# Two attention layers, each feeding top-two expert routing, with layer norms

A Trainium2 kernel in raw Bass, and a series of changes to it. Each change is traced through the code, then its result is given.

Each of two layers runs attention over 16 batches as a software pipeline of stages, with per-batch buffers rotating through `RING` = 3 slots. It then routes every token to two of eight experts through the DRAM buffers `xs` and `ys`, and works through 39 expert tiles in `SLOTS` = 3 slots. The tensor engine builds scores, weighted sums and expert products in PSUM. The scalar, vector and Pool engines normalise, choose experts, evacuate and scatter, and the sync queue moves most of the data. Every engine has its own instruction stream, and named semaphores with running counts order all work between engines and, where needed, within one.

## The inputs

The reference program's inputs, by name, type and shape:

~~~text
L0_attn_a_x: float32 [16, 256, 128]
L0_attn_a_w_qkv: float32 [128, 384]
L0_attn_a_w_out: float32 [128, 128]
L0_attn_a_head_scales: float32 [8]
L0_attn_b_Wq: float32 [128, 128]
L0_attn_b_Wk: float32 [128, 128]
L0_attn_b_Wv: float32 [128, 128]
L0_ffn_Wr: float32 [8, 128]
L0_ffn_br: float32 [8]
L0_ffn_W1: float32 [8, 512, 128]
L0_ffn_b1: float32 [8, 512]
L0_ffn_W2: float32 [8, 128, 512]
L0_ffn_b2: float32 [8, 128]
L0_ffn_gamma: float32 [128]
L0_ffn_beta: float32 [128]
~~~

## The kernel

This version passes the check below. Parts that the changes do not touch are left out, as marked.

~~~python
from contextlib import ExitStack
import numpy as np
import concourse.bass as bass
from concourse import mybir
F32 = mybir.dt.float32
BF16 = mybir.dt.bfloat16
I32 = mybir.dt.int32
U32 = mybir.dt.uint32
ACT = mybir.ActivationFunctionType
ALU = mybir.AluOpType
AX = mybir.AxisListType
P = 128
B = 16
T = 256
QC = T // P
NT = B * QC
F = 512
FC = F // P
E = 8
TILE = 256
NJ = (2 * B * T + E * (TILE - 1)) // TILE
SLOTS = 3
WCOLS = F + FC * P + FC + P
EPS = 1e-5
MASKED = -1.0e30
PIPE = 8
RING = 3
REGION = B * T + TILE
SPARE = NJ - 2 * B * T // TILE
ROW = P + 4
LC = 4
LAST_CHUNKS = NT // LC
PAIRS = 2 * B * T
COMBINE, NORM, PROJECT, STACK, MAXIMA, EXPS, LAST = range(7)
OUTPUT, ROUTE, SEND = (7, 6), (8, 7), 8
STAGES = 9
FIRST = 3
STAGES_OF = (PIPE, PIPE + 1)
assert NJ % SLOTS == 0
BANK = [dict(mxT=0, oT=1, lnT=0, tT=0, qk=1, lg=0, v=0, onT=0, pr=0, rank=0),
        dict(mxT=0, lnT=0, v=0, qk=1, tT=0, lg=0, oT=0, oT2=1, rank=1)]
LAYERS = [
# ... lines 43 to 51 left out
    def __init__(self, i, a, c):
        self.i, self.a, self.c = i, a, c
    def __add__(self, n):
        return At(self.i, self.a, self.c + n)
    def __sub__(self, n):
        return At(self.i, self.a, self.c - n)
    def __mul__(self, n):
        return At(self.i, self.a * n, self.c * n)
    def __floordiv__(self, n):
        assert self.a % n == 0
        return At(self.i, self.a // n, self.c // n)
    __radd__, __rmul__ = __add__, __mul__
class Waiting:
    def __init__(self, engine, semaphore):
        self.engine, self.semaphore = engine, semaphore
    def wait_ge(self, name, n, apart=False):
        if isinstance(n, At):
            assert n.c >= 1, (name, n.a, n.c)
            n = val(n)
            if apart:
                n = self.engine.to_reg(n)
                self.engine.wait_ge(self.semaphore("consts_made"), 1)
            self.engine.wait_ge(self.semaphore(name), n)
        elif n > 0:
            self.engine.wait_ge(self.semaphore(name), n)
def val(n):
    if not isinstance(n, At):
        return n
    return n.i * n.a + n.c if n.c else n.i * n.a
def ds(n, size):
    return bass.ds(val(n), size)
def score_banks(layer, g):
    heads = [4 * g + j for j in range(4)]
    if layer["causal"]:
        return [("wide", heads[0:2]), ("wide", heads[2:4]), ("narrow", heads)]
    return [(c, heads[2 * i:2 * i + 2]) for c in range(QC) for i in range(2)]
def build(nc, x_in, w_a, w_o, wq_t, w_b, hs_in, wr, br, wall, gamma, beta, consts, counts, id_in, pads, out):
    with ExitStack() as ctx:
        def sb(name, shape, dt=F32):
            return ctx.enter_context(nc.sbuf_tensor(name, shape, dt))
        def pb(name):
            return ctx.enter_context(nc.psum_tensor(name, [P, 512], F32))
        scr = [nc.dram_tensor(f"scr{i}", (2, 3, P, T), BF16).ap() for i in range(RING)]
        xs = nc.dram_tensor("xs", (E * REGION + SPARE * TILE, ROW), F32).ap()
        ys = nc.dram_tensor("ys", (PAIRS + (E + SPARE) * TILE, P), F32).ap()
        x = sb("x", [P, NT + 1, P])
        cst = sb("cst", [P, 5, P])
        cnt = sb("cnt", [P, 2 * E + NJ])
        identb = sb("identb", [P, P], BF16)
        halfm = sb("halfm", [P, 2, QC])
        minusb = sb("minusb", [P, P], BF16)
        maskm_n = sb("maskm_n", [P, 4, P], BF16)
        maske_n = sb("maske_n", [P, 4, P], BF16)
        earlier = sb("earlier", [P, P], BF16)
        onesb = sb("onesb", [P, P], BF16)
        ids = sb("ids", [P, NT, 2], I32)
        wqkv = [sb(f"wqkv{i}", [P, 3, P]) for i in range(2)]
        wo = sb("wo", [P, P])
        wqt = sb("wqt", [P, P])
        hs = sb("hs_sb", [P, 1])
        geo = sb("geo", [P, P])
        geo_in = sb("geo_in", [P, 1])
        wrs = sb("wrs", [P, E])
        brs = sb("brs", [P, QC, E])
        gam = sb("gam", [P, QC, P])
        bet = sb("bet", [P, QC, P])
        ident, iota8, iotaj = cst[:, 0, :], cnt[:, 0:E], cnt[:, 2 * E:2 * E + NJ]
        first_row = cnt[:, E:2 * E]
        ln = sb("ln", [P, RING, QC, P])
        stats = sb("stats", [P, 3, QC, 6])
        mv = sb("mv", [P, 3, RING, QC, 2])
        rstd = sb("rstd", [P, 3, RING, QC, 2])
        lnT = sb("lnT", [P, RING, T])
        parts = sb("parts", [P, RING, 2, 3, T], BF16)
        vaug = sb("vaug", [P, RING, QC, 16, 32])
        qst = sb("qst", [P, RING, 16, T], BF16)
        kst = sb("kst", [P, RING, 16, T], BF16)
        mx = sb("mx", [P, RING, 32])
        mparts = sb("mparts", [32, RING, 2, P], BF16)
        prob = sb("prob", [P, 2, 4, 512])
        oT = sb("oT", [P, RING, 4, T])
        rden = sb("rden", [P, QC, 16])
        on = sb("on", [P, RING, QC, P])
        onT = sb("onT", [P, RING, T])
        row = sb("row", [P, RING, QC, 2, ROW])
        tT = sb("tT", [P, RING, T])
        lg = sb("lg", [P, RING, QC, E])
        mx8 = sb("mx8", [P, RING, QC, 8])
        ix8 = sb("ix8", [P, RING, QC, 8], U32)
        ixf = sb("ixf", [P, QC, 2])
        oh = sb("oh", [P, QC, 2, E])
        ohb = sb("ohb", [P, RING, QC, E], BF16)
        place = sb("place", [P, QC, E])
# ... lines 145 to 162 left out
        wsl = sb("wsl", [P, SLOTS, WCOLS])
        xt = sb("xt", [P, SLOTS, QC, ROW])
        idw = sb("idw", [P, SLOTS, QC, 2])
        xf = sb("xf", [P, SLOTS, QC, P])
        xT = prob[:, 1, :, :].rearrange("p k (a t) -> p (k a) t", a=2)[:, 0:SLOTS, :]
        hT = prob[:, 0, 0:FC // 2, :].rearrange("p k (a t) -> p (k a) t", a=2)
        ysum = sb("ysum", [P, SLOTS, QC, P])
        yt = sb("yt", [P, SLOTS, QC, P])
        yg = sb("yg", [P, RING, 2, QC, P])
        r = sb("r", [P, RING, QC, P])
        l_stat = sb("l_stat", [P, LAST_CHUNKS, LC, 6])
        l_mv = sb("l_mv", [P, LAST_CHUNKS, LC, 2])
        l_rs = sb("l_rs", [P, LAST_CHUNKS, LC, 2])
        y_q = qst[:, :, :, :].rearrange("p s h t -> p (s h t)").bitcast(F32)\
            .rearrange("p (g k c d) -> p g k c d", k=2, c=LC, d=P)
        y_k = kst[:, :, :, :].rearrange("p s h t -> p (s h t)").bitcast(F32)
        rl = y_k[:, 0:NT * P].rearrange("p (g c d) -> p g c d", c=LC, d=P)
        y_k = y_k[:, NT * P:].rearrange("p (g k c d) -> p g k c d", k=2, c=LC, d=P)
        n_q = y_q.shape[1]
        yl = [y_q[:, g] if g < n_q else y_k[:, g - n_q] for g in range(LAST_CHUNKS)]
        pS = [pb("score0"), pb("score1")]
        pM = [pb("max0"), pb("max1")]
        pO = [pb("attn0"), pb("attn1")]
        pX = [pb("misc0"), pb("misc1")]
        pH = [pS[0], pS[1], pM[0], pM[1]]
        pXT, pY = pO[0], pO[1]
        sems = {}
        def s_(name):
            if name not in sems:
                sems[name] = ctx.enter_context(nc.semaphore(name))
            return sems[name]
        for name in """consts_in x_in proj_in weights_in consts_made geo_made filled vaug_zero wq_ps wq_made ones_set spare_in
            c_sum c_add c_stats1 c_stats c_eps c_rstd c_bias c_norm c_gam c_bet c_x
            n_stats1 n_stats n_eps n_rstd n_bias ln_ready lnT_ps lnT_sb qk_ps part1 less1 part2 less2 part3 v_ps v_sb
            max_ps max_read mxT_ps m_hi m_lo exp_ps exp_done av_done o_sb oT_ps rden_done on_done onT_ps onT_sb
            pr_ps x_ready t_stats1 t_stats t_eps t_rstd t_bias t_ready tT_ps tT_sb lg_ps lg_done mx8_done ix8_done
            ixf_done diff e_done oh_done ohb_done den_done w0_done w1_done rank_ps place_done rank_read pick_done
            placed_done index_done id_done chain tiles_known pads_in xT_ps xT_sb idw_done h_ps h_act h_dve y_ps
            ysum_sb xf_done yt_sb out_w flags_set x_bet l_add l_stats1 l_stats l_eps l_rstd l_bias l_norm l_gam
            l_x""".split():
            s_(name)
        for i in range(LAST_CHUNKS):
            s_(f"l_in{i}")
        for name in "y_in scr_w st_in m_in t_cp scat w_in xt_in y_out".split():
            for i in range(RING):
                s_(f"{name}{i}")
        block = ctx.enter_context(nc.Block())
        def steps(eng, stages, step):
            for s in range(stages):
                step(s, s, [k for k in range(stages) if 0 <= s - k < B])
            with eng.engine.Fori(0, (B - stages) // RING) as i:
                for u in range(RING):
                    step(At(i, RING, stages + u), stages + u, list(range(stages)))
            for s in range(after_loop(stages), B + stages - 1):
                step(s, s, [k for k in range(stages) if 0 <= s - k < B])
        def after_loop(stages):
            return B - (B - stages) % RING
        def attention_steps(eng, li, step):
            early = 1 - li
            steps(eng, STAGES_OF[li], lambda s, m, on_: step(s + early, m + early, [k + early for k in on_]))
        def nth(b, slot, li):
            return (b - slot) // RING + 1 + li * len(range(slot, B, RING))
        def sent(b, slot, li):
            return nth(b, slot, li) * 64
        def tok(b):
            return ds(b * QC, QC)
        def tile_of(a, b, c):
            return a[:, ds(b * QC + c, 1), :].rearrange("p a d -> p (a d)")
        CN, LN, TN = 0, 1, 2
        def dve_stats(src, which, slot):
            for c in range(QC):
                ins = nc.vector.bn_stats(stats[:, which, c, :], src(c))
            return ins
        def dve_mean_var(which, slot):
            for c in range(QC):
                ins = nc.vector.bn_aggr(mv[:, which, slot, c, :], stats[:, which, c, :])
            return ins
        def dve_eps(dve, which, pre, v, slot):
            dve.wait_ge(pre + "_stats", v)
            nc.vector.tensor_scalar(rstd[:, which, slot, :, 0], mv[:, which, slot, :, 1], EPS, None, ALU.add)\
                .then_inc(s_(pre + "_eps"), 1)
# ... lines 244 to 248 left out
        def dve_bias(dve, which, pre, v, slot):
            dve.wait_ge(pre + "_rstd", v)
            nc.vector.scalar_tensor_tensor(out=rstd[:, which, slot, :, 0], in0=mv[:, which, slot, :, 0], scalar=-1.0,
                                           in1=rstd[:, which, slot, :, 1], op0=ALU.mult, op1=ALU.mult)\
                .then_inc(s_(pre + "_bias"), 1)
        def act_normalise(act, src, dst, which, pre, v, slot):
            act.wait_ge(pre + "_bias", v)
            for c in range(QC):
                ins = nc.scalar.activation(dst(c), src(c), ACT.Identity, bias=rstd[:, which, slot, c, 0:1],
                                           scale=rstd[:, which, slot, c, 1:2])
            return ins
# ... lines 260 to 275 left out
        def early(li, s, on_):
            return li and COMBINE in on_ and MAXIMA not in on_
        def scale(eng, ops, b, slot):
            eng.wait_ge("c_norm", b + 1)
            ops.tensor_tensor(r[:, slot, :, :], r[:, slot, :, :], gam[:, :, :], ALU.mult)\
                .then_inc(s_("c_gam"), 1)
# ... lines 282 to 287 left out
        def counts_of(li):
            L0 = LAYERS[0]
            return B * L0["groups"] * L0["banks"] * li, B * L0["groups"] * li, 2 * B * li
        def names(li, s, m):
            b = [s - k for k in range(STAGES)]
            return b, [(m - k) % RING for k in range(STAGES)], [n + (B * li + 1) for n in b]
        def both_norms(li, b, V, on_):
            which = ([CN] if COMBINE in on_ and li else []) + ([LN] if NORM in on_ else [])
            return which and slice(which[0], which[-1] + 1), V[0] if li else V[1]
        def misc(li, name, n, rows=P, at=0):
            return pX[BANK[li][name]][0:rows, at:at + n]
        def act_attention(act, li):
            L = LAYERS[li]
            H, hd, G, NB = L["H"], L["hd"], L["groups"], L["banks"]
            e0, g0, o0 = counts_of(li)
            OUT, RTE = OUTPUT[li], ROUTE[li]
# ... lines 304 to 409 left out
        def stacked(b, slot, li):
            n = [16 * L["stacks"] for L in LAYERS]
            return nth(b, slot, 0) * n[li] + len(range(slot, B, RING)) * li * n[0]
        def key_rows(slot, L, j, of, n):
            src = scr[slot][1][j:j + of].rearrange("s (r h) t -> (s r) (h t)", h=L["H"])
            return src.unsqueeze(1).to_broadcast([of * L["hd"], n, L["H"] * T]) if n > 1 else src
        def query_rows(slot, L, n):
            return scr[slot][0][0:n].rearrange("s (r h) t -> r s (h t)", h=L["H"])
        def sp_attention(sp, li):
            L = LAYERS[li]
            H, hd, G, NB = L["H"], L["hd"], L["groups"], L["banks"]
            e0, g0, _ = counts_of(li)
            OUT, RTE = OUTPUT[li], ROUTE[li]
            def step(s, m, on_):
# ... lines 424 to 431 left out
                if STACK in on_:
# ... lines 433 to 435 left out
                    if isinstance(s, int) and s < STACK + RING:
                        sp.wait_ge("ones_set", 2 + li)
                    at = 0
                    for j, of, n in L["with_key"]:
                        rows = n * hd
                        dst = kst[at:at + of * rows, i3, 0:H, :].rearrange("p h t -> p (h t)")
                        nc.sync.dma_start(dst, key_rows(i3, L, j, of, n)).then_inc(s_(f"st_in{i3}"), 16)
                        for _ in range(of):
                            dst = qst[at:at + rows, i3, 0:H, :].rearrange("p h t -> p (h t)")
                            nc.sync.dma_start(dst, query_rows(i3, L, n)).then_inc(s_(f"st_in{i3}"), 16)
                            at += rows
                if RTE in on_:
# ... lines 448 to 452 left out
                    sp.wait_ge("part3", V[2], apart=True)
                    if not isinstance(s, int) or b[2] >= RING:
                        sp.wait_ge(f"st_in{i2}", stacked(b[2] - RING, i2, li), apart=True)
                    nc.sync.dma_start(scr[i2].rearrange("a s p t -> p (a s) t"),
                                 parts[:, i2, :, :, :].rearrange("p a s t -> p (a s) t"))\
                        .then_inc(s_(f"scr_w{i2}"), 16)
            attention_steps(sp, li, step)
        def pe_attention(pe, li):
            L = LAYERS[li]
            H, hd, G, NB, R = L["H"], L["hd"], L["groups"], L["banks"], L["rows"]
            e0, g0, o0 = counts_of(li)
            OUT, RTE = OUTPUT[li], ROUTE[li]
            def mask(dst, m):
                nc.tensor.matmul(dst, identb[:, :], m, start=True, stop=False, skip_group_check=True)
            def step(s, m, on_):
                b, sl, V = names(li, s, m)
                if li == 0 and isinstance(s, int) and s == MAXIMA:
                    pe.wait_ge("ones_set", 2)
                    pe.wait_ge("consts_made", 1)
                def count(k, back=0):
                    n = b[k] - back + (B * li + 1)
                    return min(n, B * (li + 1)) if isinstance(n, int) else n
                def exp_bank(st, g, k):
                    if st not in on_:
                        return
                    c, heads = score_banks(L, g)[k]
                    pe.wait_ge("exp_done", e0 + (b[st] * G + g) * NB + k - 1)
                    if k == 0 and g == 0:
                        pe.wait_ge(f"m_in{sl[st]}", nth(b[st], sl[st], li) * 32)
                    dst = pS[(g * NB + k) % 2]
                    if c == "wide":
                        mask(dst[:, :].rearrange("p (a w) -> p a w", a=2)[:, :, 0:P], maske_n[:, 0:2, :])
                        kc, q0, w = 0, 0, T
                    elif c == "narrow":
                        mask(dst[:, :], maske_n[:, :, :].rearrange("p a q -> p (a q)"))
                        kc, q0, w = 1, P, P
                    else:
                        kc, q0, w = c, 0, T
                    for i, h in enumerate(heads):
                        mm = nc.tensor.matmul(dst[:, i * w:(i + 1) * w],
                                              kst[0:R + 2, sl[st], h, kc * P:(kc + 1) * P],
                                              qst[0:R + 2, sl[st], h, q0:q0 + w],
                                              start=not L["causal"], stop=True, skip_group_check=True)
                    mm.then_inc(s_("exp_ps"), 1)
                def max_bank(g, k):
                    if MAXIMA not in on_:
                        return
                    c, heads = score_banks(L, g)[k]
                    pe.wait_ge("max_read", e0 + (b[4] * G + g) * NB + k - 1)
                    if k == 0 and g == 0:
                        pe.wait_ge(f"st_in{sl[4]}", stacked(b[4], sl[4], li))
                    dst = pM[(g * NB + k) % 2]
                    if c == "wide":
                        mask(dst[:, :].rearrange("p (a w) -> p a w", a=2)[:, :, P:T], maskm_n[:, 0:2, :])
                        qc, w = 1, T
                    elif c == "narrow":
                        mask(dst[:, :], maskm_n[:, :, :].rearrange("p a q -> p (a q)"))
                        qc, w = 0, P
                    else:
                        qc, w = c, T
                    for i, h in enumerate(heads):
                        mm = nc.tensor.matmul(dst[:, i * w:(i + 1) * w], qst[0:R, sl[4], h, qc * P:(qc + 1) * P],
                                              kst[0:R, sl[4], h, 0:w],
                                              start=not L["causal"], stop=True, skip_group_check=True)
                    mm.then_inc(s_("max_ps"), 1)
                def banks(g, k):
                    max_bank(g, k)
                    if g == 0:
                        exp_bank(LAST, G - 1, k)
                    else:
                        exp_bank(EXPS, g - 1, k)
                def weigh(st, g, kc):
                    if st not in on_:
                        return
                    bank, lo = (g, 0) if G == 2 else (g // 2, g % 2 * T)
                    if kc == 0:
                        pe.wait_ge("exp_done", e0 + (b[st] * G + g + 1) * NB)
                        if g == 0:
                            pe.wait_ge("v_sb", V[st])
                        if lo == 0:
                            pe.wait_ge("o_sb", o0 + (b[st] - 1) * 2 + bank + 1)
                    for j in range(4):
                        at, src = lo, prob[:, g % 2]
                        if not L["causal"]:
                            rhs = src[:, 2 * kc + j // 2, (j % 2) * T:(j % 2 + 1) * T]
# ... lines 538 to 642 left out
                if li == 0:
# ... lines 644 to 666 left out
                    if OUT in on_:
                        if isinstance(s, int):
                            pe.wait_ge("weights_in", 16 * 6)
                        pe.wait_ge("onT_sb", V[OUT])
                        for c in range(QC):
# ... lines 672 to 714 left out
        def dve_weights(dve):
            nc.vector.tensor_copy(identb[:, :], cst[:, 0, :])
            nc.vector.tensor_scalar(minusb[:, :], cst[:, 0, :], -1.0, None, ALU.mult)
            dve.wait_ge("proj_in", 16 * 2)
            dve.wait_ge("wq_ps", 1)
            nc.vector.tensor_copy(wqkv[0][:, 0, :], pX[0][:, 0:P])
            nc.vector.tensor_scalar(wqkv[1][:, 0, :], wqkv[1][:, 0, :], float(LAYERS[1]["hd"]) ** -0.5, None,
                                    ALU.mult).then_inc(s_("wq_made"), 1)
        def dve_constants():
            nc.vector.tensor_copy(earlier[:, :], cst[:, 3, :])
            nc.vector.tensor_copy(run[:, :], first_row)
            for a in range(4):
                nc.vector.tensor_copy(maskm_n[:, a, :], cst[:, 1, :])
                ins = nc.vector.tensor_copy(maske_n[:, a, :], cst[:, 2, :])
            ins.then_inc(s_("consts_made"), 1)
        def dve_attention(dve, li):
            L = LAYERS[li]
            H, hd, G, NB = L["H"], L["hd"], L["groups"], L["banks"]
            e0, _, _ = counts_of(li)
            OUT, RTE = OUTPUT[li], ROUTE[li]
            TNS = (OUT, RTE)[li]
            def step(s, m, on_):
# ... lines 737 to 747 left out
                def norms(i):
# ... lines 749 to 752 left out
                    if i == -1 and NORM in on_:
                        if li:
                            dve.wait_ge("c_x", V[1] - B, apart=True)
                        else:
                            part = 1 + (b[1] > 0) + (b[1] >= FIRST) if isinstance(s, int) else 3
                            dve.wait_ge("x_in", 16 * part)
                        ins = dve_stats(lambda c: tile_of(x, b[1], c), LN, slot)
                        if not (COMBINE in on_ and li):
# ... lines 761 to 776 left out
                def normed(i):
# ... lines 778 to 783 left out
                    den = rden[:, :, :].rearrange("p c h -> p (c h)")[:, i * 16:i * 16 + n]
                    dst = on[:, sl[OUT], :, :].rearrange("p c d -> p (c d)")[:, i * P:i * P + n * hd]
                    nc.vector.reciprocal(den, src[:, :, hd]).then_inc(s_("rden_done"), 1)
                    dve.wait_ge("rden_done", v)
                    nc.vector.tensor_tensor(dst.rearrange("p (n d) -> p n d", d=hd), src[:, :, 0:hd],
                                            den.unsqueeze(2).to_broadcast([P, n, hd]), ALU.mult)\
                        .then_inc(s_("on_done"), 1)
                def choose(i):
# ... lines 792 to 794 left out
                    if i == 0:
                        if li == 0 and isinstance(s, int):
                            dve.wait_ge("weights_in", 16 * 6)
                        dve.wait_ge("lg_ps", v)
                        nc.vector.tensor_tensor(lg[:, slot, :, :],
# ... lines 800 to 970 left out
        def pool_attention(pool, li):
            OUT, RTE = OUTPUT[li], ROUTE[li]
            def step(s, m, on_):
                b, sl, V = names(li, s, m)
                def send():
                    if SEND not in on_:
                        return
                    slot = sl[SEND]
                    if li == 0 and isinstance(s, int):
                        pool.wait_ge("weights_in", 16 * 6)
                    pool.wait_ge("index_done", V[SEND])
                    if not isinstance(s, int) or b[SEND]:
                        pool.wait_ge(f"scat{(slot - 1) % RING}", sent(b[SEND] - 1, (slot - 1) % RING, li))
                    pool.wait_ge(f"t_cp{slot}", nth(b[SEND], slot, li) * 16)
                    if li == 0 and isinstance(s, int):
                        pool.wait_ge("flags_set", 2)
                    nc.gpsimd.tensor_copy(row[:, slot, :, :, P].bitcast(I32), ids[:, tok(b[SEND]), :])\
                        .then_inc(s_("id_done"), 1)
                    pool.wait_ge("id_done", V[SEND], apart=True)
                    for c in range(QC):
                        for k in range(2):
                            nc.gpsimd.indirect_dma_start(
                                out=xs, out_offset=bass.IndirectOffsetOnAxis(ap=index[:, slot, c, k:k + 1], axis=0),
                                in_=row[:, slot, c, k, :], in_offset=None).then_inc(s_(f"scat{slot}"), 16)
                which, v = both_norms(li, b, V, on_)
                slot = sl[0]
                if COMBINE in on_ and li:
                    pool_sum(pool, b[0], slot)
                if li:
                    if RTE in on_:
                        pool_rstd(pool, TN, "t", V[RTE], sl[RTE])
                    send()
                if which:
                    pool_rstd(pool, which, "n", v, slot)
                if COMBINE in on_ and li and not early(li, s, on_):
                    normalise(pool, nc.gpsimd, b[0], slot)
                    scale(pool, nc.gpsimd, b[0], slot)
                    shift_and_add(pool, nc.gpsimd, b[0], slot)
                if not li:
                    if OUT in on_:
                        pool_rstd(pool, TN, "t", V[OUT], sl[OUT])
                    send()
            attention_steps(pool, li, step)
# ... lines 1014 to 1018 left out
        def dve_tiles(dve, li):
# ... lines 1020 to 1031 left out
            while d < E:
                dst = upto[k % 2]
                nc.vector.tensor_copy(dst[:, 0:d], u[:, 0:d])
                link(dve, nc.vector.tensor_tensor(dst[:, d:E], u[:, d:E], u[:, 0:E - d], ALU.add))
                u, d, k = dst, 2 * d, k + 1
            link(dve, nc.vector.tensor_tensor(past[:, :, :], iotaj.unsqueeze(2).to_broadcast([P, NJ, E]),
                                              u[:, :].unsqueeze(1).to_broadcast([P, NJ, E]), ALU.is_ge))
# ... lines 1039 to 1056 left out
        def turn(li, j, k):
            return (j - k) // SLOTS + 1 + NJ // SLOTS * li
        def before(j, n):
            return isinstance(j, int) and j < n
# ... lines 1061 to 1065 left out
        def sp_experts(sp, li):
            sp.wait_ge("tiles_known", li + 1)
            pad(nc.sync, range(E // 2, E))
            sp.wait_ge("pads_in", 16 * E * (li + 1))
            sp.wait_ge("spare_in", 16)
            for k in range(RING):
                sp.wait_ge(f"scat{k}", sent(B - 1 - (B - 1 - k) % RING, k, li))
# ... lines 1073 to 1086 left out
        def pe_experts(pe, li):
            n0 = NJ * li
            pe.wait_ge("rank_read", B * (li + 1))
            pe.wait_ge("o_sb", 2 * B * (li + 1))
            def rows_in(j, k):
                pe.wait_ge(f"xt_in{k}", turn(li, j, k) * 16)
                pe.wait_ge("xT_sb", n0 + j)
                for c in range(QC):
                    tr = nc.tensor.transpose(pXT[:, c * P:(c + 1) * P], xt[:, k, c, 0:P], ident)
                tr.then_inc(s_("xT_ps"), 1)
            def body(j, k):
                pe.wait_ge("xT_sb", n0 + j + 1)
                pe.wait_ge(f"w_in{k}", turn(li, j, k) * 16)
                pe.wait_ge("h_act", (n0 + j) * 2)
                pe.wait_ge("h_dve", (n0 + j) * 2)
                for f in range(FC):
                    nc.tensor.matmul(pH[f][:, 0:TILE], wsl[:, k, f * P:(f + 1) * P], xT[:, k, :],
                                     start=True, stop=True).then_inc(s_("h_ps"), 1)
                if not isinstance(j, int) or j + 1 < NJ:
                    rows_in(j + 1, (k + 1) % SLOTS)
                pe.wait_ge("ysum_sb", n0 + j)
                for f in range(FC):
                    pe.wait_ge("h_dve" if f % 2 else "h_act", (n0 + j) * 2 + f // 2 + 1)
                    for c in range(QC):
                        mm = nc.tensor.matmul(pY[:, c * P:(c + 1) * P], hT[:, f, c * P:(c + 1) * P],
                                              wsl[:, k, F + f * P:F + (f + 1) * P],
                                              start=(f == 0 and c == 0), stop=(f == FC - 1), skip_group_check=True)
                mm.then_inc(s_("y_ps"), 1)
            rows_in(0, 0)
            tile_loop(pe, body)
        def bias1(k, f):
            return wsl[:, k, F + FC * P + f:F + FC * P + f + 1]
        def act_experts(act, li):
            n0 = NJ * li
            act.wait_ge("tiles_known", li + 1)
            pad(nc.scalar, range(E // 2))
            def body(j, k):
                for f in (0, 2):
                    act.wait_ge("h_ps", (n0 + j) * FC + f + 1)
                    act.wait_ge("y_ps", n0 + j)
                    nc.scalar.activation(hT[:, f, :], pH[f][:, 0:TILE], ACT.Relu, bias=bias1(k, f))\
                        .then_inc(s_("h_act"), 1)
                    if f == 0:
                        first_picks(j, k)
            def first_picks(j, k):
                act.wait_ge(f"xt_in{k}", turn(li, j, k) * 16)
                act.wait_ge("yt_sb", n0 + j + 1 - SLOTS)
                for c in range(QC):
                    ins = nc.scalar.activation(xf[:, k, c, :], xt[:, k, c, 0:P], ACT.Identity,
                                               scale=xt[:, k, c, P + 2:P + 3])
                ins.then_inc(s_("xf_done"), 1)
            tile_loop(act, body)
        def dve_experts(dve, li):
            n0 = NJ * li
            def columns(j, k):
                dve.wait_ge("xT_ps", n0 + j + 1)
                nc.vector.tensor_copy(xT[:, k, :], pXT[:, 0:TILE]).then_inc(s_("xT_sb"), 1)
# ... lines 1144 to 1162 left out
                    dve.wait_ge("h_ps", (n0 + j) * FC + f + 1)
                    dve.wait_ge("y_ps", n0 + j)
                    nc.vector.tensor_scalar(hT[:, f, :], pH[f][:, 0:TILE], bias1(k, f), 0.0, ALU.add, ALU.max)\
                        .then_inc(s_("h_dve"), 1)
                if not isinstance(j, int) or j + 1 < NJ:
                    columns(j + 1, (k + 1) % SLOTS)
            columns(0, 0)
            tile_loop(dve, body)
            results(NJ - 1, (NJ - 1) % SLOTS)
        def pool_experts(pool, li):
            if not li:
                pool.wait_ge("av_done", B * LAYERS[0]["groups"])
                pool_fill(pool, LAYERS[1])
            def body(j, k):
                pool.wait_ge("yt_sb", NJ * li + j + 1, apart=True)
                for c in range(QC):
                    nc.gpsimd.indirect_dma_start(
                        out=ys, out_offset=bass.IndirectOffsetOnAxis(ap=idw[:, k, c, 0:1].bitcast(U32), axis=0),
                        in_=yt[:, k, c, :], in_offset=None).then_inc(s_(f"y_out{k}"), 16)
                if li and SLOTS + 1 <= (j.c if isinstance(j, At) else j) < SLOTS + 1 + NT:
                    at = ds(j - (SLOTS + 1), 1)
                    nc.gpsimd.tensor_tensor(x[:, at, :], x[:, at, :], bet[:, 0:1, :], ALU.add).then_inc(s_("x_bet"), 1)
            if li:
                pool.wait_ge("t_ready", 2 * B)
            tile_loop(pool, body)
        def pool_fill(pool, L):
            pair_of_ones = float(np.array([0x3F803F80], np.uint32).view(np.float32)[0])
            n = 2 * LAYERS.index(L)
            nc.gpsimd.memset(kst[L["ones"]:L["ones"] + 32, :, :, :].bitcast(F32), pair_of_ones)\
                .then_inc(s_("filled" if n else "ones_set"), 1)
            if not n:
                pool.wait_ge("ones_set", 2)
                return
            pool.wait_ge("filled", 1)
            nc.gpsimd.memset(vaug[:, :, :, :, :], 0.0).then_inc(s_("filled"), 1)
            pool.wait_ge("filled", 2)
            nc.gpsimd.memset(vaug[:, :, :, :, L["hd"]:L["hd"] + 1], 1.0).then_inc(s_("ones_set"), 1)
        @block.sync
        def _(sp):
            sp = Waiting(sp, s_)
            def load_x(lo, hi):
                nc.sync.dma_start(x[:, lo * QC:hi * QC, :],
                                  x_in[lo:hi].rearrange("b (c p) d -> p (b c) d", p=P)).then_inc(s_("x_in"), 16)
            load_x(0, 1)
            nc.sync.dma_start(cst[:, :, :], consts.rearrange("s p c -> p s c")).then_inc(s_("consts_in"), 16)
            nc.sync.dma_start(hs[:, :], hs_in).then_inc(s_("consts_in"), 16)
            nc.sync.dma_start(wqt[:, :], wq_t).then_inc(s_("consts_in"), 16)
            nc.sync.dma_start(cnt[:, 0:2 * E + NJ], counts).then_inc(s_("consts_in"), 16)
            for lo, hi in ((1, FIRST), (FIRST, B)):
                load_x(lo, hi)
                if lo == 1:
                    nc.sync.dma_start(wqkv[0][:, 1:3, :], w_a.rearrange("p (a c) -> p a c", a=2))\
                        .then_inc(s_("proj_in"), 16)
                    nc.sync.dma_start(wqkv[1][:, :, :], w_b.rearrange("p (a c) -> p a c", a=3))\
                        .then_inc(s_("proj_in"), 16)
            nc.sync.dma_start(wo[:, :], w_o).then_inc(s_("weights_in"), 16)
            nc.sync.dma_start(wrs[:, :], wr).then_inc(s_("weights_in"), 16)
            nc.sync.dma_start(brs[:, :, :], br.unsqueeze(1).to_broadcast([P, QC, E])).then_inc(s_("weights_in"), 16)
            nc.sync.dma_start(gam[:, :, :], gamma.unsqueeze(1).to_broadcast([P, QC, P])).then_inc(s_("weights_in"), 16)
            nc.sync.dma_start(bet[:, :, :], beta.unsqueeze(1).to_broadcast([P, QC, P])).then_inc(s_("weights_in"), 16)
            nc.sync.dma_start(ids[:, :, :], id_in.rearrange("p (n k) -> p n k", k=2)).then_inc(s_("weights_in"), 16)
            nc.sync.dma_start(xs[E * REGION:E * REGION + SPARE * TILE, :], pads[E * TILE:(E + SPARE) * TILE, :])\
                .then_inc(s_("spare_in"), 16)
            for li in range(2):
                sp_attention(sp, li)
                sp_experts(sp, li)
                for k in range(SLOTS):
                    sp.wait_ge(f"y_out{k}", 32 * (NJ // SLOTS) * (li + 1))
            for g in range(LAST_CHUNKS):
                for k in range(2):
                    at = k * B * T + g * LC * P
                    nc.sync.dma_start(yl[g][:, k, :, :], ys[at:at + LC * P, :].rearrange("(c p) d -> p c d", p=P))\
                        .then_inc(s_(f"l_in{g}"), 16)
            for g in range(LAST_CHUNKS):
                n = LC // QC
                sp.wait_ge("l_x", g + 1)
                nc.sync.dma_start(out[g * n:(g + 1) * n].rearrange("b (c p) d -> p (b c) d", p=P),
                                  x[:, g * LC:(g + 1) * LC, :]).then_inc(s_("out_w"), 16)
            sp.wait_ge("out_w", 16 * LAST_CHUNKS)
        @block.vector
        def _(dve):
# ... lines 1244 to 1246 left out
            nc.vector.memset(x[:, NT:NT + 1, :], 0.0)
            nc.vector.memset(vaug[:, :, :, :, :], 0.0).then_inc(s_("vaug_zero"), 1)
            dve.wait_ge("vaug_zero", 1)
            hd = LAYERS[0]["hd"]
            nc.vector.memset(vaug[:, :, :, :, hd:hd + 1], 1.0).then_inc(s_("ones_set"), 1)
            dve.wait_ge("consts_in", 64)
            link(dve, nc.vector.tensor_scalar(geo[:, :], cst[:, 4, :], hs[:, 0:1], None, ALU.mult))
            nc.vector.scalar_tensor_tensor(out=geo[:, :], in0=cst[:, 0, :],
                                           scalar=float(LAYERS[0]["hd"]) ** -0.5, in1=geo[:, :],
                                           op0=ALU.mult, op1=ALU.add).then_inc(s_("geo_made"), 1)
            for li in range(2):
                dve_attention(dve, li)
# ... lines 1259 to 1285 left out
                nc.vector.tensor_tensor(rl[:, g, :, :], rl[:, g, :, :],
                                        gam[:, 0:1, :].to_broadcast([P, LC, P]), ALU.mult).then_inc(s_("l_gam"), 1)
            def added(g):
                dve.wait_ge("x_bet", NT)
                dve.wait_ge("l_gam", g + 1)
                nc.vector.tensor_tensor(x[:, g * LC:(g + 1) * LC, :], x[:, g * LC:(g + 1) * LC, :], rl[:, g, :, :],
                                        ALU.add).then_inc(s_("l_x"), 1)
            for s in range(LAST_CHUNKS + 2):
                new, old = s < LAST_CHUNKS, s >= 2
                if new:
                    sums(s)
                    moments(s)
                if 1 <= s <= LAST_CHUNKS:
                    bias(s - 1)
                if new:
                    mean_var(s)
                if old:
                    gained(s - 2)
                if new:
                    spread(s)
                if old:
                    added(s - 2)
        @block.tensor
        def _(pe):
            pe = Waiting(pe, s_)
            pe.wait_ge("geo_made", 1)
            nc.tensor.matmul(pX[0][:, 0:P], wqt[:, :], geo[:, :], start=True, stop=True).then_inc(s_("wq_ps"), 1)
            pe.wait_ge("wq_made", 1)
            for li in range(2):
                if li:
                    pe.wait_ge("ysum_sb", NJ)
                    pe.wait_ge("ones_set", 3)
                pe_attention(pe, li)
                pe_experts(pe, li)
        @block.scalar
        def _(act):
            act = Waiting(act, s_)
            act.wait_ge("consts_in", 64)
            nc.scalar.activation(geo_in[:, :], hs[:, :], ACT.Identity)
            for li in range(2):
                act.wait_ge("ones_set", 2 + li)
                act_attention(act, li)
                act_experts(act, li)
            for g in range(LAST_CHUNKS):
                act.wait_ge("l_bias", g + 1)
                for c in range(LC):
                    ins = nc.scalar.activation(rl[:, g, c, :], rl[:, g, c, :], ACT.Identity, bias=l_rs[:, g, c, 0:1],
                                               scale=l_rs[:, g, c, 1:2])
                ins.then_inc(s_("l_norm"), 1)
        @block.gpsimd
        def _(pool):
            pool = Waiting(pool, s_)
            pool_fill(pool, LAYERS[0])
            for k in range(2):
                nc.gpsimd.memset(row[:, :, :, k, P + 2:ROW], 1.0 - k).then_inc(s_("flags_set"), 1)
            pool.wait_ge("vaug_zero", 1)
            for li in range(2):
                pool_attention(pool, li)
                pool_experts(pool, li)
            for g in range(LAST_CHUNKS):
                pool.wait_ge("l_eps", g + 1)
                nc.gpsimd.tensor_tensor(l_rs[:, g, :, 1], l_rs[:, g, :, 0],
                                        halfm[:, :, :].rearrange("p a c -> p (a c)"), ALU.pow)\
                    .then_inc(s_("l_rstd"), 1)
def kernel(**inputs):
    import numpy as _np
    import concourse.bacc as _bacc
    from concourse import mybir as _mybir
    from concourse.bass_utils import run_bass_kernel_spmd as _run
    a = {k: _np.ascontiguousarray(v) for k, v in inputs.items()}
    D = P
    def by_row(w, H):
        return w.reshape(D, H, D // H).transpose(0, 2, 1).reshape(D, D)
    HA, HB = LAYERS[0]["H"], LAYERS[1]["H"]
    wqkv = a["L0_attn_a_w_qkv"]
    dirs = _np.array([[(i >> 2 & 1) * 2 - 1, (i >> 1 & 1) * 2 - 1, (i & 1) * 2 - 1] for i in range(HA)],
                     dtype=_np.float32) / _np.sqrt(3.0, dtype=_np.float32)
    consts = _np.zeros((5, P, P), _np.float32)
    i = _np.arange(P)
    consts[0] = _np.eye(P, dtype=_np.float32)
    consts[1] = _np.where(i[None, :] > i[:, None], MASKED, 0.0)
    consts[2] = _np.where(i[None, :] < i[:, None], MASKED, 0.0)
    consts[3] = _np.where(i[:, None] < i[None, :], 1.0, 0.0)
    for h in range(HA):
        for r1 in range(3):
            for r2 in range(3):
                consts[4][r1 * HA + h, r2 * HA + h] = dirs[h, r1] * dirs[h, r2]
# ... lines 1373 to 1384 left out
    arrays = {
        "x_in": a["L0_attn_a_x"],
        "w_a": _np.concatenate([by_row(wqkv[:, D:2 * D], HA), wqkv[:, 2 * D:]], axis=1),
        "w_o": a["L0_attn_a_w_out"],
# ... lines 1389 to 1391 left out
        "hs_in": _np.tile(a["L0_attn_a_head_scales"], D // HA).reshape(D, 1),
# ... lines 1393 to 1401 left out
    for name, array in arrays.items():
        array = _np.ascontiguousarray(array)
        given["in_" + name] = array
        aps[name] = nc.dram_tensor("in_" + name, array.shape, _mybir.dt.from_np(array.dtype),
                                   kind="ExternalInput").ap()
    out = nc.dram_tensor("out_x", (B, T, D), F32, kind="ExternalOutput").ap()
# ... lines 1408 to 1411 left out
~~~

## The check

Each version is built for the chip and then run in the instruction-level simulator with its race detector on. The run must end, and the outputs must be finite and agree with the reference within bounds. A version can fail by a data race (a PSUM bank conflict among them), a semaphore race, a deadlock, NaN or inf, wrong values, a read of memory that it has not written, or a refusal by the build. The simulator fills memory that was never written with NaN and refuses most reads of bytes that still belong to an earlier tile.

## Change 1, to the kernel above

This one passes the check and is taken as given; a later change starts from it.

~~~diff
--- before.py
+++ after.py
@@ -100,7 +100,9 @@
         identb = sb("identb", [P, P], BF16)
         halfm = sb("halfm", [P, 2, QC])
         minusb = sb("minusb", [P, P], BF16)
+        maskm_w = sb("maskm_w", [P, 2, 2, P], BF16)
         maskm_n = sb("maskm_n", [P, 4, P], BF16)
+        maske_w = sb("maske_w", [P, 2, 2, P], BF16)
         maske_n = sb("maske_n", [P, 4, P], BF16)
         earlier = sb("earlier", [P, P], BF16)
         onesb = sb("onesb", [P, P], BF16)
~~~

## Change 2, to the kernel above

~~~diff
--- before.py
+++ after.py
@@ -1191,7 +1191,6 @@
             nc.gpsimd.memset(kst[L["ones"]:L["ones"] + 32, :, :, :].bitcast(F32), pair_of_ones)\
                 .then_inc(s_("filled" if n else "ones_set"), 1)
             if not n:
-                pool.wait_ge("ones_set", 2)
                 return
             pool.wait_ge("filled", 1)
             nc.gpsimd.memset(vaug[:, :, :, :, :], 0.0).then_inc(s_("filled"), 1)
@@ -1338,7 +1337,7 @@
             pool_fill(pool, LAYERS[0])
             for k in range(2):
                 nc.gpsimd.memset(row[:, :, :, k, P + 2:ROW], 1.0 - k).then_inc(s_("flags_set"), 1)
-            pool.wait_ge("vaug_zero", 1)
+            pool.wait_ge("consts_made", 1)
             for li in range(2):
                 pool_attention(pool, li)
                 pool_experts(pool, li)
~~~

The diff removes the wait on `ones_set` from the first `pool_fill` and makes Pool wait on `consts_made` instead of `vaug_zero` before its layer loop. Two things are to be checked: whether every access to the `kst` rows that the first `pool_fill` sets stays ordered after its memset, and whether the vector engine can raise `consts_made` without any work that Pool does after the new wait.

The first `pool_fill` writes `kst[L["ones"]:L["ones"] + 32, :, :, :]` and adds 1 to `ones_set`; the vector memset of the `vaug` ones column adds another 1. The tensor engine still has `pe.wait_ge("ones_set", 2)` at `MAXIMA`, and the sync queue `sp.wait_ge("ones_set", 2 + li)` before its first stacks, so these accesses to `kst` stay ordered.

The deleted line also held back Pool's own next instruction, the memset of `row[:, :, :, k, P + 2:ROW]`. That memset covers 128 partitions from 0, the `kst` one only 32 from `L["ones"]`, a value that is not printed but should lie above 0, since the stacks fill `kst` from row 0. Each Q7 core takes 16 partitions, counted from the instruction's first one, so the cores divide the two memsets differently, and two cores write the same partitions, in different buffers. The Trainium skill's GPSIMD page says consecutive Pool instructions are no barrier between Q7 cores. With no completion wait between, the two memsets race.

`consts_made` is raised in `dve_constants`, whose call is not printed. If a wait for Pool's `_rstd` precedes that call, both engines wait on each other. Either way the new wait follows these memsets in Pool's queue, so the race is met first.

Verdict: it fails with a data race.

Result: the version failed with a data race.

~~~text
RaceCondition: Serialization hazard (Pool instruction with Q7 core 0 writing SBUF partitions 96-111 then Pool instruction with Q7 core 6 writing SBUF partitions 96-111): the earlier instruction is Pool instruction #5 and engine Pool is only synchronized with Pool instructions through #4 when the current instruction issues; two Q7 cores both reading, or both writing, the same 16 SBUF partitions at the same time can corrupt data and hang the Pool engine (seen on trn2 hardware). Make the Pool engine wait for the earlier instruction's completion before it issues the current one.
Earlier instruction:
I-12110 :  PL Memset out=[dt.float32@kst_set+589824:[[6144, 32], [1, 6144]]] mode=Const constant=1065369472  update:S[ones_set]++1
Current instruction:
[cut]
~~~

## Change 3, to the kernel above

~~~diff
--- before.py
+++ after.py
@@ -1320,10 +1320,10 @@
         @block.scalar
         def _(act):
             act = Waiting(act, s_)
-            act.wait_ge("consts_in", 64)
-            nc.scalar.activation(geo_in[:, :], hs[:, :], ACT.Identity)
+            act.wait_ge("ones_set", 1)
             for li in range(2):
-                act.wait_ge("ones_set", 2 + li)
+                if li:
+                    act.wait_ge("ones_set", 2)
                 act_attention(act, li)
                 act_experts(act, li)
             for g in range(LAST_CHUNKS):
@@ -1338,7 +1338,7 @@
             pool_fill(pool, LAYERS[0])
             for k in range(2):
                 nc.gpsimd.memset(row[:, :, :, k, P + 2:ROW], 1.0 - k).then_inc(s_("flags_set"), 1)
-            pool.wait_ge("vaug_zero", 1)
+            pool.wait_ge("consts_made", 1)
             for li in range(2):
                 pool_attention(pool, li)
                 pool_experts(pool, li)
~~~

The diff drops the scalar engine's `consts_in` wait and `geo_in` activation, lowers its `ones_set` thresholds to 1 and 2, and makes Pool wait on `consts_made` instead of `vaug_zero`. Two things are to be checked: whether each `ones_set` threshold still covers the fills that its layer needs, and whether `consts_made` can be raised without work that Pool does after its wait.

`ones_set` has three printed increments: the `kst` memset of Pool's first `pool_fill`, the vector memset of `vaug[:, :, :, :, hd:hd + 1]`, and the last memset of `pool_fill(pool, LAYERS[1])`. Pool makes its first one before any wait. The printed wait before the vector one is `dve.wait_ge("vaug_zero", 1)`, on that engine's own memset. No printed line orders these two.

The scalar engine now begins with `act.wait_ge("ones_set", 1)`. Two unordered increments can each bring the count to 1, so the wait may pass after either fill and guarantees neither: a semaphore race. The layer 1 threshold of 2 is already met by the two layer 0 fills and does not cover the third. That wait stands behind all of layer 0 in the scalar queue, so the count of 1 is met first.

`consts_made` is raised in `dve_constants`, whose call is not printed. Pool's wait for it follows `pool_fill`, and the vector increment of `ones_set` precedes `dve.wait_ge("consts_in", 64)`, so both racing increments happen whatever that wait does.

Verdict: it fails with a semaphore race.

Result: the version failed with a semaphore race.

~~~text
SemaphoreRace: Activation (I-9866) waits for semaphore $110 ones_set >= 1, which can be met by Pool (I-12108) (incremented it to 1) and also by DVE (I-1530) (incremented it to 2): on hardware the wait may pass after either.
~~~

## Change 4, on top of change 1

~~~diff
--- before.py
+++ after.py
@@ -112,7 +112,6 @@
         wqt = sb("wqt", [P, P])
         hs = sb("hs_sb", [P, 1])
         geo = sb("geo", [P, P])
-        geo_in = sb("geo_in", [P, 1])
         wrs = sb("wrs", [P, E])
         brs = sb("brs", [P, QC, E])
         gam = sb("gam", [P, QC, P])
@@ -193,7 +192,7 @@
             if name not in sems:
                 sems[name] = ctx.enter_context(nc.semaphore(name))
             return sems[name]
-        for name in """consts_in x_in proj_in weights_in consts_made geo_made filled vaug_zero wq_ps wq_made ones_set spare_in
+        for name in """consts_in x_in proj_in weights_in bf_made consts_made filled wq_ps wq_made ones_set spare_in
             c_sum c_add c_stats1 c_stats c_eps c_rstd c_bias c_norm c_gam c_bet c_x
             n_stats1 n_stats n_eps n_rstd n_bias ln_ready lnT_ps lnT_sb qk_ps part1 less1 part2 less2 part3 v_ps v_sb
             max_ps max_read mxT_ps m_hi m_lo exp_ps exp_done av_done o_sb oT_ps rden_done on_done onT_ps onT_sb
@@ -483,7 +482,7 @@
                         pe.wait_ge(f"m_in{sl[st]}", nth(b[st], sl[st], li) * 32)
                     dst = pS[(g * NB + k) % 2]
                     if c == "wide":
-                        mask(dst[:, :].rearrange("p (a w) -> p a w", a=2)[:, :, 0:P], maske_n[:, 0:2, :])
+                        mask(dst[:, :], maske_w[:, :, :, :].rearrange("p a b q -> p (a b q)"))
                         kc, q0, w = 0, 0, T
                     elif c == "narrow":
                         mask(dst[:, :], maske_n[:, :, :].rearrange("p a q -> p (a q)"))
@@ -505,7 +504,7 @@
                         pe.wait_ge(f"st_in{sl[4]}", stacked(b[4], sl[4], li))
                     dst = pM[(g * NB + k) % 2]
                     if c == "wide":
-                        mask(dst[:, :].rearrange("p (a w) -> p a w", a=2)[:, :, P:T], maskm_n[:, 0:2, :])
+                        mask(dst[:, :], maskm_w[:, :, :, :].rearrange("p a b q -> p (a b q)"))
                         qc, w = 1, T
                     elif c == "narrow":
                         mask(dst[:, :], maskm_n[:, :, :].rearrange("p a q -> p (a q)"))
@@ -1316,16 +1315,18 @@
             for li in range(2):
                 if li:
                     pe.wait_ge("ysum_sb", NJ)
-                    pe.wait_ge("ones_set", 3)
+                    pe.wait_ge("ones_set", 2)
+                else:
+                    pe.wait_ge("ones_set", 1)
                 pe_attention(pe, li)
                 pe_experts(pe, li)
         @block.scalar
         def _(act):
             act = Waiting(act, s_)
-            act.wait_ge("consts_in", 64)
-            nc.scalar.activation(geo_in[:, :], hs[:, :], ACT.Identity)
+            act.wait_ge("ones_set", 1)
             for li in range(2):
-                act.wait_ge("ones_set", 2 + li)
+                if li:
+                    act.wait_ge("ones_set", 2)
                 act_attention(act, li)
                 act_experts(act, li)
             for g in range(LAST_CHUNKS):
@@ -1340,7 +1341,7 @@
             pool_fill(pool, LAYERS[0])
             for k in range(2):
                 nc.gpsimd.memset(row[:, :, :, k, P + 2:ROW], 1.0 - k).then_inc(s_("flags_set"), 1)
-            pool.wait_ge("vaug_zero", 1)
+            pool.wait_ge("consts_made", 1)
             for li in range(2):
                 pool_attention(pool, li)
                 pool_experts(pool, li)
~~~

The diff feeds the wide score masks from `maske_w` and `maskm_w`, removes `geo_in`, edits the semaphore list, lowers `ones_set` thresholds and makes Pool wait on `consts_made` instead of `vaug_zero`. Two things are to be checked: whether `consts_made` can be raised without work that Pool does after its wait, and whether `maske_w` and `maskm_w` are written before the mask matmuls read them.

`consts_made` is raised by the last line of `dve_constants`, a vector function whose call is not printed. Pool's new wait for it follows `pool_fill(pool, LAYERS[0])` and the `flags_set` memsets, so it cannot hold back the first `kst` fill.

`dve_constants` writes `maskm_n` and `maske_n`. The version it starts from only declares `maskm_w` and `maske_w`, and this diff adds reads of them but no writer. The wide masks of a causal layer therefore read memory never written, a fault that lies in the score stages.

An earlier line breaks first. The scalar block now opens with `act.wait_ge("ones_set", 1)`. Pool's `kst` memset adds 1 and the vector engine's memset of the `vaug` ones column adds 1, with no order between them. A count of 1 can mean either fill, which is a semaphore race. `pe.wait_ge("ones_set", 1)` has the same low threshold, but stands behind `wq_made`. The scalar wait heads its queue and needs only those opening fills, so it is met before any mask matmul. The edited semaphore list is harmless, since `s_` creates a missing name.

Verdict: it fails with a semaphore race.

Result: the version failed with a semaphore race.

~~~text
SemaphoreRace: Activation (I-9867) waits for semaphore $109 ones_set >= 1, which can be met by Pool (I-12109) (incremented it to 1) and also by DVE (I-1530) (incremented it to 2): on hardware the wait may pass after either.
~~~
